# A change to a kernel

A Trainium2 kernel in Tile for eight cores. Each change is traced through the code before it is run; then its result is given, and at the end why.

## The kernel

This version passes the check below.

~~~python
from contextlib import ExitStack
import numpy as np
from concourse import bass, mybir
from concourse.masks import make_identity
BF = mybir.dt.bfloat16
F32 = mybir.dt.float32
I32 = mybir.dt.int32
ACT = mybir.ActivationFunctionType
ALU = mybir.AluOpType
AX = mybir.AxisListType
ET = mybir.EngineType
T, D = 512, 256
L = 8
N = T // L
SWEEPS = 3
S0, G0 = 1, 4
TOL = 2.0 ** -8
GROUPS = [list(range(8))]
def input_shard_spec():
    return {
        "x": (("core_a", "core_b", "hbm"), None, None),
        "cond_1024": (("core_a", "core_b", "hbm"), None),
    }
def kernel(tc, ins, outs):
    nc = tc.nc
    out = outs[0]
    x, cond = ins["x"], ins["cond_1024"]
    with ExitStack() as es:
        pool = es.enter_context(tc.sbuf_pool(name="const", bufs=1))
        sb = es.enter_context(tc.sbuf_pool(name="work", bufs=3))
        ps = es.enter_context(tc.psum_pool(name="ps", bufs=1))
        xt = pool.tile([128, 4, D], BF, name="xt")
        wx0 = pool.tile([128, 2, 1024], BF, name="wx0")
        wh0 = pool.tile([128, 2, 1024], BF, name="wh0")
        w1 = pool.tile([128, 4, 512], BF, name="w1")
        wx1 = pool.tile([128, 2, 256], BF, name="wx1")
        wh1 = pool.tile([128, 2, 256], BF, name="wh1")
        rowsA = pool.tile([128, 128], BF, name="rowsA")
        rowsB = pool.tile([128, 128], BF, name="rowsB")
        ct = pool.tile([128, 2], BF, name="ct")
        idt = pool.tile([128, 128], BF, name="idt")
        idts = pool.tile([128, 128], BF, name="idts")
        warm = pool.tile([128, 1], F32, name="warm")
        zeros = pool.tile([128, 128], BF, name="zeros")
        row = lambda a: a.rearrange("(m p) -> m p", p=128)
        nc.vector.memset(zeros[:], 0.0)
        with tc.manual_schedule(engines={ET.Pool}):
            nc.gpsimd.memset(rowsA[:], 0.0)
            nc.gpsimd.dma_start(out=rowsA[0:8, :], in_=row(ins["L0_cond_b"]))
            make_identity(nc, idt[:])
            nc.gpsimd.memset(rowsB[:], 0.0)
        with tc.manual_schedule(engines={ET.SP, ET.Activation}):
            def columns(w, n, m, e):
                cols = slice(m * 128, e * 128)
                nc.sync.dma_start(out=w[:, :, cols], in_=ins[n].rearrange("(k p) m -> p k m", p=128)[:, :, cols])
            nc.scalar.activation(warm[:], zeros[:, 0:1], ACT.Sigmoid)
            xj = x[0].rearrange("(p j) d -> p j d", j=4)
            nc.sync.dma_start(out=xt[:, 1:3], in_=xj[:, 1:3])
            columns(wx0, "L0_cond_Wx", 6, 8)
            columns(wx0, "L0_cond_Wx", 0, 2)
            columns(wx0, "L0_cond_Wx", 2, 4)
            nc.sync.dma_start(out=xt[:, 0:4:3], in_=xj[:, 0:4:3])
            columns(wx0, "L0_cond_Wx", 4, 6)
            for m in (6, 0, 2, 4):
                columns(wh0, "L0_cond_Wh", m, m + 2)
            nc.sync.dma_start(out=w1[:], in_=ins["L1_cond_w_W"].rearrange("(k p) m -> p k m", p=128))
            nc.sync.dma_start(out=wx1[:], in_=ins["L1_cond_wx_W"].rearrange("(k p) m -> p k m", p=128))
            nc.sync.dma_start(out=wh1[:], in_=ins["L1_cond_wh_W"].rearrange("(k p) m -> p k m", p=128))
        ones = pool.tile([128, 1], BF, name="ones")
        nc.gpsimd.memset(ones[:], 1.0)
        slot = lambda s: (s - S0) % L
        xT = pool.tile([128, 2, L, N], BF, name="xT")
        xW = pool.tile([128, L, 8, N], BF, name="xW")
        ind = pool.tile([128, 8, 128], BF, name="ind")
        HB, GH, CB = ([None] + [pool.tile([128, 2, N + 2], BF, name=f"{n}{p}") for p in range(1, SWEEPS + 1)]
                      for n in ("HB", "GH", "CB"))
        START, END = slice(1, N + 1), slice(2, N + 2)
        PIECES = [(0, 2), (2, 1), (3, 1), (4, 1), (5, 1), (6, 1), (7, 1)]
        Y = [pool.tile([n * N, D], BF, name=f"Y{s}") for s, n in PIECES]
        every = [pool.tile([n * N, 8, D], BF, name=f"every{s}") for s, n in PIECES]
        bA = pool.tile([128, 8], F32, name="bA")
        mx = pool.tile([1, 1], F32, name="mx")
        mxs = pool.tile([1, 8], F32, name="mxs")
        sl = lambda m: slice(m * 128, (m + 1) * 128)
        GATE = {"g": 6, "i": 0, "f": 2, "o": 4}
        def mm(dst, w, rhs):
            nc.tensor.matmul(dst, w, rhs, start=False, stop=True, skip_group_check=True)
        def inject(dst, src, w=None):
            nc.tensor.matmul(dst, idt[:] if w is None else w, src, start=True, stop=False, skip_group_check=True)
        with tc.manual_schedule(engines={ET.PE, ET.Activation, ET.DVE, ET.Pool}):
            nc.vector.tensor_copy(ind[:], idt[:, 0:8].unsqueeze(2).to_broadcast([128, 8, 128]))
            for p in range(1, SWEEPS + 1):
                nc.gpsimd.memset(CB[p][:, :, 1:2], 0.0)
            halves = lambda a: a[:].rearrange("p (c h) -> p h c", h=2)
            for h in range(2):
                nc.gpsimd.tensor_copy(halves(idts)[:, h], halves(idt)[:, 1 - h])
            ys = [pool.tile([128, 2, 2, N], BF, name=f"y{s}") for s, n in PIECES[:-1]]
            lasts = {n: pool.tile([128, 2, 2, N], BF, name=f"last_{n}") for n in ("x2", "zh", "ut")}
            for y in [*ys[1:], *lasts.values()]:
                nc.gpsimd.memset(y[:, :, 1], 0.0)
            with nc.allow_non_contiguous_dma(reason="256 values"):
                nc.gpsimd.dma_start(out=ct[:], in_=cond[0].rearrange("(k p) -> p k", p=128))
            nc.gpsimd.dma_start(out=rowsB[0:4, :], in_=row(ins["L1_cond_w_b"]))
            nc.gpsimd.dma_start(out=rowsB[4:6, :], in_=row(ins["L1_cond_wh_b"]))
            nc.gpsimd.dma_start(out=rowsB[6:8, :], in_=row(ins["L1_cond_wx_b"]))
            wt = ps.tile([128, 128], F32, name="wt", tag="o")
            for i in range(18):
                nc.tensor.matmul(wt[:], zeros[:], zeros[:], start=True, stop=True)
            tps, TURNS = {}, ((0,), (1,), (2, 3))
            def x_turn(i, tags):
                js = TURNS[i]
                if len(tags) == 1:
                    both = ps.tile([128, 2, len(js), 128], BF, name="tp", tag=tags)
                for k in range(2):
                    tps[i, k] = both[:, k] if len(tags) == 1 else ps.tile([128, len(js), 128], BF, name="tp", tag=tags[k])[:]
                    for e, j in enumerate((l + S0) % 4 for l in js):
                        nc.tensor.transpose(tps[i, k][:, e], xt[:, j, k * 128:(k + 1) * 128], (idt if j else idts)[:])
            def x_copy(eng, i, k, hss=(0, 1)):
                js = TURNS[i]
                h = slice(hss[0], hss[-1] + 1)
                dst = xT[:, k].rearrange("p (h j) c -> p h j c", j=4)[:, h, js[0]:js[-1] + 1]
                (nc.vector.tensor_copy if eng == "v" else nc.scalar.copy)(
                    dst, tps[i, k].rearrange("p j (c h) -> p h j c", h=2)[:, h])
            x_turn(0, "fo")
            x_turn(1, "zi")
            for i in range(2):
                for k in range(2):
                    x_copy("vs"[k], i, k, [0])
            for k in range(2):
                x_copy("v", 1, k, [1])
            blocks = {}
            def x_block(key, steps, ms, tag):
                blocks[key] = ps.tile([128, len(ms), len(steps), N], F32, name="pt", tag=tag), steps, ms[0]
            def x_bias(key, ms, start=True):
                pt, steps, m0 = blocks[key]
                nc.tensor.matmul(pt[:, ms[0] - m0:ms[-1] + 1 - m0], rowsA[:], ind[:, ms[0]:ms[-1] + 1, 0:len(steps) * N],
                                 start=start, stop=not start, skip_group_check=True)
            def x_part(key, ms, bias="first"):
                if bias == "first":
                    x_bias(key, ms)
                pt, steps, m0 = blocks[key]
                for k in range(2):
                    for m in ms:
                        nc.tensor.matmul(pt[:, m - m0], wx0[:, k, sl(m)], xT[:, k, steps[0]:steps[-1] + 1, :],
                                         start=(bias in ("last", "none") and k == 0 and m == ms[0]), stop=(k == 1),
                                         skip_group_check=True)
                if bias == "last":
                    x_bias(key, ms, start=False)
            def evac(eng, key, ms=None, es=None):
                pt, steps, m0 = blocks[key]
                ms, es = ms or range(m0, m0 + pt.shape[1]), es or range(len(steps))
                m, e = slice(ms[0], ms[-1] + 1), slice(es[0], es[-1] + 1)
                dst = xW[:, steps[0] + e.start:steps[0] + e.stop, m, :].rearrange("p s m c -> p m s c")
                src = pt[:, ms[0] - m0:ms[-1] + 1 - m0, e, :]
                if eng == "a":
                    for j in range(len(ms)):
                        nc.scalar.activation(dst[:, j], src[:, j], ACT.Identity, bias=bA[:, ms[j]:ms[j] + 1])
                elif eng == "b":
                    bias = bA[:, m].unsqueeze(2).unsqueeze(3).to_broadcast([128, len(ms), len(es), N])
                    nc.vector.tensor_tensor(dst, src, bias, ALU.add)
                else:
                    (nc.vector.tensor_copy if eng == "v" else nc.scalar.copy)(dst, src)
            COLS = {n: range(m, m + 2) for n, m in GATE.items()}
            IF, OG = range(0, 4), range(4, 8)
            E0, E1 = range(0, 1), range(1, 2)
            def direct(s, gates, bias="first"):
                for n in gates:
                    if (n, s) not in blocks:
                        x_block((n, s), [s], COLS[n], n)
                    x_part((n, s), COLS[n], bias)
            def beside(tick, place):
                match tick, place:
                    case 1, "o":
                        x_turn(2, "t")
                        x_part("fo1", COLS["o"], "there")
                        x_copy("s", 2, 0, [0])
                    case 1, "c":
                        x_copy("v", 2, 1, [0])
                        evac("b", "i01")
                        for n in "gifo":
                            x_block((n, 2), [2], COLS[n], n)
                            x_bias((n, 2), COLS[n])
                        direct(2, "gifo", "there")
                    case 1, "th":
                        early("o", "fo1")
                        evac("s", ("g", 2))
                        evac("s", ("i", 2))
                    case 1, "h":
                        evac("v", ("f", 2))
                        evac("v", ("o", 2))
                        evac("b", "fo1")
                    case 2, "o":
                        x_block("fo0", [0], range(2, 6), "QP")
                        x_part("fo0", range(2, 6), "none")
                    case 2, "pe":
                        direct(3, "gifo")
                        x_block("og2", [4, 5], OG, "R")
                        x_part("og2", OG, "none")
                    case 2, "so":
                        evac("s", ("g", 3))
                    case 2, "c":
                        evac("b", "fo0")
                    case 2, "th":
                        evac("s", ("i", 3))
                        evac("s", ("f", 3))
                    case 2, "h":
                        evac("v", ("o", 3))
                        evac("b", "og2", es=E0)
                        for k in range(2):
                            x_copy("v", 2, k, [1])
                    case 3, "pe":
                        x_block("if2", [4, 5], IF, "z")
                        x_part("if2", IF, "none")
                        x_block("og3", [6, 7], OG, "QP")
                        x_part("og3", OG, "none")
                    case 3, "c":
                        evac("b", "if2", es=E0)
                    case 3, "th":
                        evac("a", "og3", COLS["g"])
                    case 3, "h":
                        evac("b", "og2", es=E1)
                        evac("b", "if2", es=E1)
                    case 4, "pe":
                        x_block("if3", [6, 7], IF, "t")
                        x_part("if3", IF, "none")
                    case 4, "so":
                        evac("a", "og3", COLS["o"])
                    case 4, "u":
                        evac("b", "if3", es=E0)
                    case 5, "c":
                        evac("b", "if3", COLS["i"], E1)
                    case 6, "c":
                        evac("b", "if3", COLS["f"], E1)
                    case 5, "so":
                        for B in (*HB[1:], *GH[1:]):
                            nc.gpsimd.tensor_copy(B[:, :, 1:2], ct[:].unsqueeze(2))
            def inject_gate(n, s):
                bank = ps.tile([128, 2, N], F32, name=f"p{n}", tag=n)
                inject(bank[:], xW[:, slot(s), GATE[n]:GATE[n] + 2, :])
                return bank
            def inject_r():
                R = ps.tile([128, 2, N], F32, name="R", tag="R")
                inject(R[:], ind[:, 0:2, 0:N], rowsB[:])
                return R
            tile = lambda name: sb.tile([128, 2, N], BF, name=name)
            steps = []
            st = (None, None, None)
            for p in range(SWEEPS):
                if p > 0:
                    st = tuple(B[p][:, :, START] for B in (HB, CB, GH))
                for s in range(S0 if p == 0 else 0, L):
                    if s == L - 1:
                        new = tuple(B[p + 1][:, :, END] for B in (HB, CB, GH))
                    else:
                        new = tuple(tile(n)[:] for n in ("hn", "cn", "gn"))
                    if p == 0 and s < G0:
                        new = (new[0] if s > S0 else None, new[1], None)
                    steps.append((s, st, new, p == SWEEPS - 1, p > 0 or s >= G0))
                    st = new
            gap = {i: (B, sb.tile([128, 2, N - 1], BF, name=f"dd{i}"), sb.tile([128, 2, N - 1], BF, name=f"d2{i}"))
                   for i, B in enumerate((HB, CB, GH))}
            def gap_diff(i):
                B, dd, _ = gap[i]
                nc.vector.tensor_tensor(dd[:], B[SWEEPS - 1][:, :, 2:N + 1], B[SWEEPS][:, :, 2:N + 1], ALU.subtract)
            def gap_square(i):
                _, dd, d2 = gap[i]
                nc.vector.tensor_tensor(d2[:], dd[:], dd[:], ALU.mult)
            HELD = len(PIECES) - 3, slice(3 * N // 4, N)
            def store(eng, q, rows):
                s, n = PIECES[q]
                dst = out.rearrange("r (c s) d -> s c r d", s=L)
                for e in range(n):
                    r0, r1 = max(rows.start, e * N), min(rows.stop, (e + 1) * N)
                    eng.dma_start(out=dst[s + e, r0 - e * N:r1 - e * N], in_=every[q][r0:r1])
            def send(cc, q):
                cuts = [slice(0, N // 2), slice(N // 2, N)] if q == len(PIECES) - 1 else [slice(0, PIECES[q][1] * N)]
                incs = [cc.remote_dma_broadcast_einops(every[q][a], Y[q][a], remote_sem=cc.sems[q + i], repeat="R p d -> S p R d")
                        for i, a in enumerate(cuts)]
                for i, a in enumerate(cuts):
                    cc.wait_inc(cc.sems[q + i], incs[i], acquire=[every[q][a]])
                    if q == HELD[0]:
                        store(nc.sync, q, slice(0, HELD[1].start))
                    elif q == HELD[0] + 1:
                        store(nc.sync, q, slice(0, N // 2))
                        store(nc.sync, q, slice(N // 2, N))
                    else:
                        store(nc.sync, q, a)
            gt0 = {n: sb.tile([128, 2, 2, N], BF, name=f"s{n}01") for n in "gi"} | {n: sb.tile([128, 2, 1, N], BF, name=f"s{n}1") for n in "fo"}
            def early(n, key):
                pt, _, m0 = blocks[key]
                for j, m in enumerate(COLS[n]):
                    nc.scalar.activation(gt0[n][:, j], pt[:, m - m0], ACT.Tanh if n == "g" else ACT.Sigmoid, bias=bA[:, m:m + 1])
            x_block("g01", [0, 1], COLS["g"], "QP")
            x_block("i01", [0, 1], COLS["i"], "R")
            x_block("fo1", [1], range(2, 6), "z")
            x_part("g01", COLS["g"], "none")
            blocks["b"] = ps.tile([128, 8], F32, name="bt", tag="g")
            nc.tensor.matmul(blocks["b"][:], rowsA[:], idt[:, 0:8], start=True, stop=True)
            nc.vector.tensor_copy(bA[:], blocks["b"][:])
            for k in range(2):
                x_copy("v", 0, k, [1])
            x_part("i01", COLS["i"], "none")
            early("g", "g01")
            early("i", "i01")
            evac("b", "g01")
            x_part("fo1", COLS["f"], "none")
            early("f", "fo1")
            nt = len(steps)
            with tc.collective(replica_groups=GROUPS, shared_outs=[e[:] for e in every] + [mxs[:]], sems=len(PIECES) + 2) as cc:
                banks = x2 = pend = R = None
                copies, out_y, parts = [], [], [None, None]
                def product(dst, w, rhs):
                    for m in range(2):
                        for k in range(2):
                            mm(dst[:, m], w(k, m), rhs[:, k])
                RX, RG = (lambda k, m: w1[:, k, sl(m)]), (lambda k, m: w1[:, 2 + k, sl(m)])
                ZX, ZG = (lambda k, m: w1[:, k, sl(2 + m)]), (lambda k, m: w1[:, 2 + k, sl(2 + m)])
                QG, PX = (lambda k, m: wh1[:, k, sl(m)]), (lambda k, m: wx1[:, k, sl(m)])
                def emit_y(s):
                    q = next((i for i, (a, n) in enumerate(PIECES) if a + n - 1 == s), None)
                    if q is None:
                        return
                    n = PIECES[q][1]
                    if s == L - 2:
                        tp = [ps.tile([128, 128], BF, name=f"tpo{k}", tag="ft"[k])[:] for k in range(2)]
                    else:
                        tp_all = ps.tile([128, D], BF, name="tpo", tag="t")
                        tp = [tp_all[:, k * 128:(k + 1) * 128] for k in range(2)]
                    for k in range(2):
                        nc.tensor.transpose(tp[k], ys[q][:, k], idt[:])
                    if s == L - 2:
                        return [lambda eng, k=k: eng(Y[q][:, k * 128:(k + 1) * 128], tp[k][0:n * N]) for k in range(2)] + [lambda: send(cc, q)]
                    def copy(eng):
                        eng(Y[q][:], tp_all[0:n * N])
                        send(cc, q)
                    copies.append(copy)
                for tick in range(nt):
                    gru = tick > 0 and steps[tick - 1][4]
                    s, (h, c, _), (hn, cn, _), _, _ = steps[tick]
                    gt = {}
                    for n in "gifo":
                        beside(tick, n)
                        if h is None:
                            gt[n] = gt0[n][:, :, tick if n in "gi" else 0]
                            continue
                        product(banks[n], lambda k, m: wh0[:, k, sl(GATE[n] + m)], h)
                        gt[n] = tile(f"s{n}")[:]
                        nc.scalar.activation(gt[n], banks[n][:], ACT.Tanh if n == "g" else ACT.Sigmoid)
                    beside(tick, "pe")
                    beside(tick, "so")
                    if pend is not None:
                        pend()
                        pend = None
                    if c is None:
                        nc.vector.tensor_tensor(cn, gt["i"], gt["g"], ALU.mult)
                    else:
                        t1, t2 = tile("t1"), tile("t2")
                        nc.vector.tensor_tensor(t1[:], gt["i"], gt["g"], ALU.mult)
                        nc.vector.tensor_tensor(t2[:], gt["f"], c, ALU.mult)
                        if out_y:
                            out_y.pop()()
                        nc.vector.tensor_tensor(cn, t1[:], t2[:], ALU.add)
                    beside(tick, "c")
                    if gru:
                        s1, (_, _, g), (_, _, gn), emit, _ = steps[tick - 1]
                        if R is None:
                            R = inject_r()
                        product(R, RX, x2)
                        QP = ps.tile([128, 4, N], F32, name="QP", tag="QP")
                        if tick == nt - 1:
                            for part in parts:
                                product(R, RG, part)
                            P = ps.tile([128, 2, N], F32, name="P", tag="g")
                            inject(QP[:, 0:2], ind[:, 4:6, 0:N], rowsB[:])
                            product(QP, QG, g)
                        else:
                            P = QP[:, 2:4]
                            inject(QP[:], ind[:, 4:8, 0:N], rowsB[:])
                            product(QP[:, 2:4], PX, x2)
                            if g is not None:
                                product(R, RG, g)
                                product(QP, QG, g)
                        Z = ps.tile([128, 2, N], F32, name="Z", tag="z")
                        inject(Z[:], ind[:, 2:4, 0:N], rowsB[:])
                        product(Z, ZX, x2)
                        if g is not None:
                            product(Z, ZG, g)
                        if tick > 1 and steps[tick - 2][3]:
                            emit_y(steps[tick - 2][0])
                        if tick == nt - 1:
                            inject(P[:], ind[:, 6:8, 0:N], rowsB[:])
                            product(P, PX, x2)
                        beside(tick, "z")
                        rr = tile("rr")
                        nc.scalar.activation(rr[:], R[:], ACT.Sigmoid)
                        R = None
                    if hn is not None:
                        th = tile("th")
                        nc.scalar.activation(th[:], cn, ACT.Tanh)
                    beside(tick, "th")
                    if gru:
                        z = tile("z")
                        nc.scalar.activation(z[:], Z[:], ACT.Sigmoid)
                        while copies and tick < nt - 1:
                            copies.pop()(nc.scalar.copy)
                        rq = tile("rq")
                        nc.vector.tensor_tensor(rq[:], rr[:], QP[:, 0:2], ALU.mult)
                    def add_rq():
                        mm(P[:], idt[:], rq[:])
                    if tick + 1 < nt:
                        banks = {n: (blocks[n, tick + 1][0][:, :, 0, :] if (n, tick + 1) in blocks else None) if tick < 3 else inject_gate(n, steps[tick + 1][0]) for n in "gifo"}
                    if gru:
                        add_rq()
                        R = inject_r()
                    while copies:
                        copies.pop()(nc.vector.tensor_copy)
                    if hn is not None:
                        nc.vector.tensor_tensor(hn, gt["o"], th[:], ALU.mult)
                    if steps[tick][4] and tick < nt - 1:
                        x2n = tile("x2")
                        nc.vector.tensor_tensor(x2n[:, :], xT[:, :, slot(s), :], hn, ALU.add)
                    beside(tick, "h")
                    if gru:
                        tm = tile("tm")
                        nc.scalar.activation(tm[:], P[:], ACT.Tanh)
                        u = tile("u")
                        nc.vector.tensor_scalar(u[:], z[:], -1.0, 1.0, ALU.mult, ALU.add)
                        beside(tick, "u")
                        zh = None if g is None else tile("zh")
                        if g is not None:
                            nc.vector.tensor_tensor(zh[:], z[:], g, ALU.mult)
                        def pend(u=u, tm=tm, zh=zh, gn=gn, x2=x2, s1=s1, emit=emit):
                            if zh is None:
                                nc.vector.tensor_tensor(gn, u[:], tm[:], ALU.mult)
                                return
                            ut = tile("ut")
                            nc.vector.tensor_tensor(ut[:], u[:], tm[:], ALU.mult)
                            parts[:] = zh, ut
                            if not emit:
                                nc.vector.tensor_tensor(gn, zh[:], ut[:], ALU.add)
                                return
                            q = [i for i, (a, n) in enumerate(PIECES) if a <= s1][-1]
                            y = ys[q][:, :, s1 - PIECES[q][0]]
                            if s1 < L - 2:
                                nc.vector.tensor_tensor(gn, zh[:], ut[:], ALU.add)
                                out_y.append(lambda: nc.vector.tensor_tensor(y, x2[:, :], gn, ALU.add))
                            else:
                                xz = tile("xz")
                                nc.vector.tensor_tensor(xz[:], x2[:, :], zh[:], ALU.add)
                                nc.vector.tensor_tensor(gn, zh[:], ut[:], ALU.add)
                                nc.vector.tensor_tensor(y, xz[:], ut[:], ALU.add)
                    if steps[tick][4] and tick < nt - 1:
                        x2 = x2n
                pend()
                _, (_, _, g), (h, _, gn), _, _ = steps[-1]
                xs = xT[:, :, slot(L - 1), :]
                x2, zh, ut = (lasts[n][:, :, 0] for n in ("x2", "zh", "ut"))
                nc.vector.tensor_tensor(x2, xs, h, ALU.add)
                P, Q, Z = (ps.tile([128, 2, N], F32, name=n, tag=t) for n, t in (("P", "o"), ("Q", "QP"), ("Z", "z")))
                rr, z, rq, tm, u = (tile(n) for n in ("rr", "z", "rq", "tm", "u"))
                product(R, RX, xs)
                inject(Z[:], ind[:, 2:4, 0:N], rowsB[:])
                product(Z, ZX, xs)
                product(R, RX, h)
                inject(Q[:], ind[:, 4:6, 0:N], rowsB[:])
                product(R, RG, parts[0])
                inject(P[:], ind[:, 6:8, 0:N], rowsB[:])
                product(R, RG, parts[1])
                nc.scalar.activation(rr[:], R[:], ACT.Sigmoid)
                product(Z, ZX, h)
                product(Q, QG, g)
                halves = emit_y(L - 2)
                product(Z, ZG, g)
                halves[0](nc.scalar.copy)
                nc.scalar.activation(z[:], Z[:], ACT.Sigmoid)
                product(P, PX, xs)
                product(P, PX, h)
                gap_diff(0)
                gap_diff(1)
                nc.vector.tensor_tensor(rq[:], rr[:], Q[:], ALU.mult)
                halves[1](nc.vector.tensor_copy)
                halves[2]()
                yt = [ps.tile([128, 128], F32, name=f"yt{k}", tag="gi"[k]) for k in range(2)]
                for k in range(2):
                    nc.tensor.matmul(yt[k][:], lasts["x2"][:, k], idt[:], start=True, stop=False, skip_group_check=True)
                mm(P[:], idt[:], rq[:])
                nc.scalar.activation(tm[:], P[:], ACT.Tanh)
                nc.vector.tensor_scalar(u[:], z[:], -1.0, 1.0, ALU.mult, ALU.add)
                nc.vector.tensor_tensor(zh, z[:], g, ALU.mult)
                for k in range(2):
                    mm(yt[k][:], lasts["zh"][:, k], idt[:])
                nc.vector.tensor_tensor(ut, u[:], tm[:], ALU.mult)
                gap_square(1)
                for k in range(2):
                    mm(yt[k][:], lasts["ut"][:, k], idt[:])
                nc.vector.tensor_tensor(gn, zh, ut, ALU.add)
                gap_square(0)
                nc.vector.tensor_copy(Y[-1][:, 0:128], yt[0][0:N])
                nc.scalar.copy(Y[-1][:, 128:], yt[1][0:N])
                store(nc.scalar, *HELD)
                send(cc, len(PIECES) - 1)
                gap_diff(2)
                gap_square(2)
                sums = ps.tile([1, 3, N - 1], F32, name="sums", tag="t")
                for i in range(3):
                    for k in range(2):
                        nc.tensor.matmul(sums[:, i], ones[:], gap[i][2][:, k], start=(k == 0), stop=(k == 1), skip_group_check=True)
                nc.vector.tensor_reduce(mx[:], sums[:], AX.XY, ALU.max)
                inc = cc.remote_dma_broadcast_einops(mxs[:], mx[:], remote_sem=cc.sems[-1], repeat="R p f -> S p (R f)")
                cc.wait_inc(cc.sems[-1], inc, acquire=[mxs[:]])
            top = pool.tile([1, 1], F32, name="top")
            nc.vector.tensor_reduce(top[:], mxs[:], AX.X, ALU.max)
            v = nc.values_load(top[0:1, 0:1].bitcast(I32), min_val=0, max_val=2 ** 31 - 1)
            with tc.If(v > int(np.float32(D * TOL ** 2).view(np.int32)), preferred_fallthrough_block=False):
                xo = pool.tile([128, 2, T], BF, name="xo")
                wo = pool.tile([128, 8, T], BF, name="wo")
                yo = pool.tile([128, 2, T], BF, name="yo")
                for s in range(L):
                    nc.vector.tensor_copy(xo[:].rearrange("p k (c s) -> p s k c", s=L)[:, s], xT[:, :, slot(s)])
                    nc.vector.tensor_copy(wo[:].rearrange("p m (c s) -> p s m c", s=L)[:, s], xW[:, slot(s)])
                one = lambda name, n=2: pool.tile([128, n, 1], BF, name=name)
                h, c, g = one("h1"), one("c1"), one("g1")
                nc.vector.tensor_copy(h[:], HB[1][:, :, 1:2])
                nc.vector.tensor_copy(g[:], HB[1][:, :, 1:2])
                nc.vector.memset(c[:], 0.0)
                xi, wi, gs, gg, t1, t2, th, x2, fu, rq, tm, dl, yi = (
                    one(f"o{i}", n) for i, n in enumerate((2, 8, 6, 2, 2, 2, 2, 2, 4, 2, 2, 2, 2)))
                with tc.For_i(0, T, 1) as i:
                    nc.vector.tensor_copy(xi[:], xo[:, :, bass.ds(i, 1)])
                    nc.vector.tensor_copy(wi[:], wo[:, :, bass.ds(i, 1)])
                    A = ps.tile([128, 8, 1], F32, name="A", tag="i")
                    inject(A[:], wi[:])
                    for m in range(8):
                        for k in range(2):
                            mm(A[:, m], wh0[:, k, sl(m)], h[:, k])
                    nc.scalar.activation(gs[:], A[:, 0:6], ACT.Sigmoid)
                    nc.scalar.activation(gg[:], A[:, 6:8], ACT.Tanh)
                    nc.vector.tensor_tensor(t1[:], gs[:, 0:2], gg[:], ALU.mult)
                    nc.vector.tensor_tensor(t2[:], gs[:, 2:4], c[:], ALU.mult)
                    nc.vector.tensor_tensor(c[:], t1[:], t2[:], ALU.add)
                    nc.scalar.activation(th[:], c[:], ACT.Tanh)
                    nc.vector.tensor_tensor(h[:], gs[:, 4:6], th[:], ALU.mult)
                    nc.vector.tensor_tensor(x2[:], xi[:], h[:], ALU.add)
                    G = ps.tile([128, 8, 1], F32, name="G", tag="R")
                    inject(G[:], ind[:, :, 0:1], rowsB[:])
                    for m in range(2):
                        for k in range(2):
                            mm(G[:, 4 + m], wh1[:, k, sl(m)], g[:, k])
                            mm(G[:, 6 + m], wx1[:, k, sl(m)], x2[:, k])
                            for j in (m, 2 + m):
                                mm(G[:, j], w1[:, k, sl(j)], x2[:, k])
                                mm(G[:, j], w1[:, 2 + k, sl(j)], g[:, k])
                    nc.scalar.activation(fu[:], G[:, 0:4], ACT.Sigmoid)
                    nc.vector.tensor_tensor(rq[:], fu[:, 0:2], G[:, 4:6], ALU.mult)
                    mm(G[:, 6:8], idt[:], rq[:])
                    nc.scalar.activation(tm[:], G[:, 6:8], ACT.Tanh)
                    nc.vector.tensor_tensor(dl[:], g[:], tm[:], ALU.subtract)
                    nc.vector.tensor_tensor(dl[:], dl[:], fu[:, 2:4], ALU.mult)
                    nc.vector.tensor_tensor(g[:], tm[:], dl[:], ALU.add)
                    nc.vector.tensor_tensor(yi[:], x2[:], g[:], ALU.add)
                    nc.vector.tensor_copy(yo[:, :, bass.ds(i, 1)], yi[:])
                again = [pool.tile([128, 8, D], BF, name=f"again{j}") for j in range(4)]
                for j in range(4):
                    tp = ps.tile([128, D], BF, name="tp2", tag="t")
                    for k in range(2):
                        nc.tensor.transpose(tp[:, k * 128:(k + 1) * 128], yo[:, k, j * 128:(j + 1) * 128], idt[:])
                    nc.scalar.copy(xt[:, j], tp[:])
                with tc.collective(replica_groups=GROUPS, shared_outs=[a[:] for a in again], sems=4) as cc:
                    for j in range(4):
                        inc = cc.remote_dma_broadcast_einops(again[j][:], xt[:, j], remote_sem=cc.sems[j], repeat="R p d -> S p R d")
                        cc.wait_inc(cc.sems[j], inc, acquire=[again[j][:]])
                        nc.sync.dma_start(out=out.rearrange("r (j p) d -> j p r d", j=4)[j], in_=again[j][:])
~~~

## The check

Each version is built for the chip and then run in the instruction-level simulator with its race detector on. The run must end, and the outputs must be finite and agree with the reference within bounds. A version can fail by a data race, a semaphore race, a deadlock, NaN or inf, wrong values, a read of memory that it has not written, or a refusal by the build. The simulator fills memory that was never written with NaN and refuses most reads of bytes that still belong to an earlier tile. Tile gives a tile its slot at its first write; tiles of one tag take their slots in the order in which the code first writes them, while other ready work may be reordered; a deadlock over slots is found when the kernel is built.

## Change 1, to the kernel above

~~~diff
--- before.py
+++ after.py
@@ -35,7 +35,7 @@
         w1 = pool.tile([128, 4, 512], BF, name="w1")
         wx1 = pool.tile([128, 2, 256], BF, name="wx1")
         wh1 = pool.tile([128, 2, 256], BF, name="wh1")
-        rowsA = pool.tile([128, 128], BF, name="rowsA")
+        rowsA = pool.tile([8, 128], BF, name="rowsA")
         rowsB = pool.tile([128, 128], BF, name="rowsB")
         ct = pool.tile([128, 2], BF, name="ct")
         idt = pool.tile([128, 128], BF, name="idt")
@@ -45,14 +45,16 @@
         row = lambda a: a.rearrange("(m p) -> m p", p=128)
         nc.vector.memset(zeros[:], 0.0)
         with tc.manual_schedule(engines={ET.Pool}):
-            nc.gpsimd.memset(rowsA[:], 0.0)
-            nc.gpsimd.dma_start(out=rowsA[0:8, :], in_=row(ins["L0_cond_b"]))
             make_identity(nc, idt[:])
+            halves = lambda a: a[:].rearrange("p (c h) -> p h c", h=2)
+            for h in range(2):
+                nc.gpsimd.tensor_copy(halves(idts)[:, h], halves(idt)[:, 1 - h])
             nc.gpsimd.memset(rowsB[:], 0.0)
         with tc.manual_schedule(engines={ET.SP, ET.Activation}):
             def columns(w, n, m, e):
                 cols = slice(m * 128, e * 128)
                 nc.sync.dma_start(out=w[:, :, cols], in_=ins[n].rearrange("(k p) m -> p k m", p=128)[:, :, cols])
+            nc.scalar.dma_start(out=rowsA[:], in_=row(ins["L0_cond_b"]))
             nc.scalar.activation(warm[:], zeros[:, 0:1], ACT.Sigmoid)
             xj = x[0].rearrange("(p j) d -> p j d", j=4)
             nc.sync.dma_start(out=xt[:, 1:3], in_=xj[:, 1:3])
@@ -65,7 +67,6 @@
                 columns(wh0, "L0_cond_Wh", m, m + 2)
             nc.sync.dma_start(out=w1[:], in_=ins["L1_cond_w_W"].rearrange("(k p) m -> p k m", p=128))
             nc.sync.dma_start(out=wx1[:], in_=ins["L1_cond_wx_W"].rearrange("(k p) m -> p k m", p=128))
-            nc.sync.dma_start(out=wh1[:], in_=ins["L1_cond_wh_W"].rearrange("(k p) m -> p k m", p=128))
         ones = pool.tile([128, 1], BF, name="ones")
         nc.gpsimd.memset(ones[:], 1.0)
         slot = lambda s: (s - S0) % L
@@ -91,9 +92,6 @@
             nc.vector.tensor_copy(ind[:], idt[:, 0:8].unsqueeze(2).to_broadcast([128, 8, 128]))
             for p in range(1, SWEEPS + 1):
                 nc.gpsimd.memset(CB[p][:, :, 1:2], 0.0)
-            halves = lambda a: a[:].rearrange("p (c h) -> p h c", h=2)
-            for h in range(2):
-                nc.gpsimd.tensor_copy(halves(idts)[:, h], halves(idt)[:, 1 - h])
             ys = [pool.tile([128, 2, 2, N], BF, name=f"y{s}") for s, n in PIECES[:-1]]
             lasts = {n: pool.tile([128, 2, 2, N], BF, name=f"last_{n}") for n in ("x2", "zh", "ut")}
             for y in [*ys[1:], *lasts.values()]:
@@ -103,6 +101,7 @@
             nc.gpsimd.dma_start(out=rowsB[0:4, :], in_=row(ins["L1_cond_w_b"]))
             nc.gpsimd.dma_start(out=rowsB[4:6, :], in_=row(ins["L1_cond_wh_b"]))
             nc.gpsimd.dma_start(out=rowsB[6:8, :], in_=row(ins["L1_cond_wx_b"]))
+            nc.gpsimd.dma_start(out=wh1[:], in_=ins["L1_cond_wh_W"].rearrange("(k p) m -> p k m", p=128))
             wt = ps.tile([128, 128], F32, name="wt", tag="o")
             for i in range(18):
                 nc.tensor.matmul(wt[:], zeros[:], zeros[:], start=True, stop=True)
@@ -121,27 +120,37 @@
                 dst = xT[:, k].rearrange("p (h j) c -> p h j c", j=4)[:, h, js[0]:js[-1] + 1]
                 (nc.vector.tensor_copy if eng == "v" else nc.scalar.copy)(
                     dst, tps[i, k].rearrange("p j (c h) -> p h j c", h=2)[:, h])
+            blocks = {}
+            def x_block(key, steps, ms, tag):
+                blocks[key] = ps.tile([128, len(ms), len(steps), N], F32, name="pt", tag=tag), steps, ms[0]
+            def x_bias(key, ms, start=True):
+                pt, steps, m0 = blocks[key]
+                nc.tensor.matmul(pt[:, ms[0] - m0:ms[-1] + 1 - m0], rowsA[:], ind[0:8, ms[0]:ms[-1] + 1, 0:len(steps) * N],
+                                 start=start, stop=not start, skip_group_check=True)
+            COLS = {n: range(m, m + 2) for n, m in GATE.items()}
+            IF, OG = range(0, 4), range(4, 8)
+            E0, E1 = range(0, 1), range(1, 2)
+            x_block("g01", [0, 1], COLS["g"], "QP")
+            x_block("i01", [0, 1], COLS["i"], "R")
+            x_block("fo1", [1], range(2, 6), "t")
+            x_bias("g01", COLS["g"])
+            x_bias("fo1", range(2, 6))
             x_turn(0, "fo")
             x_turn(1, "zi")
+            x_bias("i01", COLS["i"])
             for i in range(2):
                 for k in range(2):
                     x_copy("vs"[k], i, k, [0])
             for k in range(2):
                 x_copy("v", 1, k, [1])
-            blocks = {}
-            def x_block(key, steps, ms, tag):
-                blocks[key] = ps.tile([128, len(ms), len(steps), N], F32, name="pt", tag=tag), steps, ms[0]
-            def x_bias(key, ms, start=True):
-                pt, steps, m0 = blocks[key]
-                nc.tensor.matmul(pt[:, ms[0] - m0:ms[-1] + 1 - m0], rowsA[:], ind[:, ms[0]:ms[-1] + 1, 0:len(steps) * N],
-                                 start=start, stop=not start, skip_group_check=True)
-            def x_part(key, ms, bias="first"):
+            def x_part(key, ms, bias="first", es=None):
                 if bias == "first":
                     x_bias(key, ms)
                 pt, steps, m0 = blocks[key]
+                es = es or range(len(steps))
                 for k in range(2):
                     for m in ms:
-                        nc.tensor.matmul(pt[:, m - m0], wx0[:, k, sl(m)], xT[:, k, steps[0]:steps[-1] + 1, :],
+                        nc.tensor.matmul(pt[:, m - m0, es[0]:es[-1] + 1], wx0[:, k, sl(m)], xT[:, k, steps[es[0]]:steps[es[-1]] + 1, :],
                                          start=(bias in ("last", "none") and k == 0 and m == ms[0]), stop=(k == 1),
                                          skip_group_check=True)
                 if bias == "last":
@@ -152,17 +161,11 @@
                 m, e = slice(ms[0], ms[-1] + 1), slice(es[0], es[-1] + 1)
                 dst = xW[:, steps[0] + e.start:steps[0] + e.stop, m, :].rearrange("p s m c -> p m s c")
                 src = pt[:, ms[0] - m0:ms[-1] + 1 - m0, e, :]
-                if eng == "a":
-                    for j in range(len(ms)):
-                        nc.scalar.activation(dst[:, j], src[:, j], ACT.Identity, bias=bA[:, ms[j]:ms[j] + 1])
-                elif eng == "b":
+                if eng == "b":
                     bias = bA[:, m].unsqueeze(2).unsqueeze(3).to_broadcast([128, len(ms), len(es), N])
                     nc.vector.tensor_tensor(dst, src, bias, ALU.add)
                 else:
                     (nc.vector.tensor_copy if eng == "v" else nc.scalar.copy)(dst, src)
-            COLS = {n: range(m, m + 2) for n, m in GATE.items()}
-            IF, OG = range(0, 4), range(4, 8)
-            E0, E1 = range(0, 1), range(1, 2)
             def direct(s, gates, bias="first"):
                 for n in gates:
                     if (n, s) not in blocks:
@@ -171,66 +174,69 @@
             def beside(tick, place):
                 match tick, place:
                     case 1, "o":
-                        x_turn(2, "t")
+                        x_turn(2, "z")
+                        x_copy("s", 2, 0, [0])
                         x_part("fo1", COLS["o"], "there")
-                        x_copy("s", 2, 0, [0])
+                        early("o", "fo1")
                     case 1, "c":
                         x_copy("v", 2, 1, [0])
-                        evac("b", "i01")
                         for n in "gifo":
                             x_block((n, 2), [2], COLS[n], n)
                             x_bias((n, 2), COLS[n])
                         direct(2, "gifo", "there")
                     case 1, "th":
-                        early("o", "fo1")
                         evac("s", ("g", 2))
                         evac("s", ("i", 2))
                     case 1, "h":
                         evac("v", ("f", 2))
                         evac("v", ("o", 2))
-                        evac("b", "fo1")
+                        evac("v", "i01")
                     case 2, "o":
                         x_block("fo0", [0], range(2, 6), "QP")
                         x_part("fo0", range(2, 6), "none")
                     case 2, "pe":
+                        blocks["b"] = ps.tile([128, 8], F32, name="bt", tag="g")
+                        nc.tensor.matmul(blocks["b"][:], rowsA[:], idt[0:8, 0:8], start=True, stop=True)
+                        nc.vector.tensor_copy(bA[:], blocks["b"][:])
                         direct(3, "gifo")
-                        x_block("og2", [4, 5], OG, "R")
-                        x_part("og2", OG, "none")
+                        x_block(4, [4], range(8), "R")
+                        x_part(4, range(8), "none")
                     case 2, "so":
                         evac("s", ("g", 3))
                     case 2, "c":
-                        evac("b", "fo0")
+                        evac("v", "fo1")
                     case 2, "th":
                         evac("s", ("i", 3))
                         evac("s", ("f", 3))
                     case 2, "h":
                         evac("v", ("o", 3))
-                        evac("b", "og2", es=E0)
+                        evac("b", "fo0")
+                        evac("b", 4, OG)
+                    case 3, "pe":
+                        x_block(5, [5], range(8), "QP")
+                        x_part(5, range(8), "none")
+                    case 3, "so":
                         for k in range(2):
-                            x_copy("v", 2, k, [1])
-                    case 3, "pe":
-                        x_block("if2", [4, 5], IF, "z")
-                        x_part("if2", IF, "none")
-                        x_block("og3", [6, 7], OG, "QP")
-                        x_part("og3", OG, "none")
+                            x_copy("s", 2, k, [1])
+                        x_block(6, [6], range(8), "t")
+                        x_part(6, range(8))
                     case 3, "c":
-                        evac("b", "if2", es=E0)
+                        evac("b", 4, IF)
                     case 3, "th":
-                        evac("a", "og3", COLS["g"])
+                        evac("s", 6, OG)
                     case 3, "h":
-                        evac("b", "og2", es=E1)
-                        evac("b", "if2", es=E1)
-                    case 4, "pe":
-                        x_block("if3", [6, 7], IF, "t")
-                        x_part("if3", IF, "none")
+                        evac("b", 5, OG)
+                    case 4, "c":
+                        evac("b", 5, IF)
                     case 4, "so":
-                        evac("a", "og3", COLS["o"])
-                    case 4, "u":
-                        evac("b", "if3", es=E0)
+                        evac("s", 6, IF)
+                    case 4, "z":
+                        x_block(7, [7], range(8), "t")
+                        x_part(7, range(8), "none")
                     case 5, "c":
-                        evac("b", "if3", COLS["i"], E1)
+                        evac("b", 7, OG)
                     case 6, "c":
-                        evac("b", "if3", COLS["f"], E1)
+                        evac("b", 7, IF)
                     case 5, "so":
                         for B in (*HB[1:], *GH[1:]):
                             nc.gpsimd.tensor_copy(B[:, :, 1:2], ct[:].unsqueeze(2))
@@ -288,22 +294,17 @@
             gt0 = {n: sb.tile([128, 2, 2, N], BF, name=f"s{n}01") for n in "gi"} | {n: sb.tile([128, 2, 1, N], BF, name=f"s{n}1") for n in "fo"}
             def early(n, key):
                 pt, _, m0 = blocks[key]
-                for j, m in enumerate(COLS[n]):
-                    nc.scalar.activation(gt0[n][:, j], pt[:, m - m0], ACT.Tanh if n == "g" else ACT.Sigmoid, bias=bA[:, m:m + 1])
-            x_block("g01", [0, 1], COLS["g"], "QP")
-            x_block("i01", [0, 1], COLS["i"], "R")
-            x_block("fo1", [1], range(2, 6), "z")
-            x_part("g01", COLS["g"], "none")
-            blocks["b"] = ps.tile([128, 8], F32, name="bt", tag="g")
-            nc.tensor.matmul(blocks["b"][:], rowsA[:], idt[:, 0:8], start=True, stop=True)
-            nc.vector.tensor_copy(bA[:], blocks["b"][:])
+                m = COLS[n][0] - m0
+                nc.scalar.activation(gt0[n][:], pt[:, m:m + 2], ACT.Tanh if n == "g" else ACT.Sigmoid)
+            for e in (E0, E1):
+                x_part("g01", COLS["g"], "there", e)
+            early("g", "g01")
             for k in range(2):
                 x_copy("v", 0, k, [1])
-            x_part("i01", COLS["i"], "none")
-            early("g", "g01")
+            x_part("i01", COLS["i"], "there")
             early("i", "i01")
-            evac("b", "g01")
-            x_part("fo1", COLS["f"], "none")
+            evac("v", "g01")
+            x_part("fo1", COLS["f"], "there")
             early("f", "fo1")
             nt = len(steps)
             with tc.collective(replica_groups=GROUPS, shared_outs=[e[:] for e in every] + [mxs[:]], sems=len(PIECES) + 2) as cc:
~~~

### Trace

1. Hunks in order.
- `rowsA` shrinks from [128,128] to [8,128]; its memset and Pool DMA go.
- The `idts` copies and `halves` move up behind `make_identity`, on Pool.
- `rowsA` is loaded by `nc.scalar.dma_start`.
- The `wh1` load moves from sync to gpsimd, after the `rowsB` loads.
- `x_block`, `x_bias` and the COLS/IF/OG/E0/E1 names move up. Blocks g01 (tag QP), i01 (R) and fo1 (now t, was z) are declared and biased early.
- `x_part` gains `es`; `evac` loses "a".
- `beside`: turn 2 goes to tag z, bt (tag g) goes to tick 2, and og2/if2/og3/if3 become blocks 4 (R), 5 (QP), 6 (t) and 7 (t), with new evacuation places.
- `early` becomes one activation without bias; the first parts are "there".

2. Operands of the [8,128] `rowsA`. `row(ins["L0_cond_b"])` is 1024 values as 8 rows of 128, so the DMA fills every byte and the removed memset guarded nothing still read. Each reader now contracts over 8: `rowsA[:]` with `ind[0:8, ...]`, and `rowsA[:]` with `idt[0:8, 0:8]`. Both operands start at partition 0. `ind[p,m,c]` is 1 where p == m, so row m of the bias lands in block m. The K=8 matmul uses row group 0, which the K=128 matmuls into the same bank also use, so the PSUM warning about disjoint row tiles does not describe this pair. No stale reader of 128 rows remains.

3. Could the scalar-queue load be a cast? The Trainium skill's DMA page ties casting to the GpSimd queue, and `rowsA` is BF. The weights and `x` reach BF tiles through `nc.sync`, so those inputs are already bf16. The dtype of the bias input is not printed, and biases were loaded only on gpsimd so far. This stays a residual risk; no printed line shows a different dtype. `wh1` on gpsimd is legal either way, and its first reader, `product(QP, QG, g)`, comes ticks later.

4. Are names defined before use? `halves` is defined in the first Pool block, and its later reassignment comes from `emit_y(L - 2)`. `idts` is written after `idt` on Pool; its reader is turn 2, where (3+1)%4 = 0. `early` is defined before the tick loop calls `beside`. COLS precedes its first `x_block`. No caller passes "a" to `evac` any more.

5. Early blocks, by bank. g01 is [128,2,2,64] F32, 1024 B, in QP. `x_bias("g01")` has start=True and writes all 256 columns. `x_part(..., "there", E0)` then writes `pt[:, m - m0, 0:1]` with start False, from `xT[:, k, 0:1]`; E1 does column half 1 from slot 1. Bits are set everywhere, so both accumulate. fo1's bias covers m 2 to 5 (256 columns), and f is added now, o in tick 1. i01 is the same in R. Were the xT slots written? Turn 0 with h=0 gives slot 0, turn 1 gives slot 1, both copied before the parts. `early` reads `pt[:, m:m+2]` with m = 0 for g, i and f, and 4-2 = 2 for o. The shapes [128,2,2,64] and [128,2,1,64] match `gt0`.

6. Is `gt0["o"]` read before it is written? At tick 0 `hn` is None, because s = S0, and f is not read since c is None. At tick 1 `beside(1, "o")` runs `early("o", "fo1")` ahead of `gt["o"]`'s use in `hn`. Written first.

7. Tag t. Order: fo1, block 6, block 7, then the `emit_y` tiles. fo1's last reader is `evac("v", "fo1")` at tick 2 "c"; block 6's first write is tick 3 "so". Block 6 is read at tick 3 "th" (OG) and tick 4 "so" (IF); block 7 is first written at tick 4 "z", and `beside(tick, "z")` sits inside `if gru`. `steps[3]` is s = 4 = G0, so gru holds at tick 4. Block 7 is read at ticks 5 and 6 "c". No reader follows its successor's first write.

8. Tag z: tps[1,0], turn 2, then Z. Turn 1's copies all precede tick 1. Turn 2 is [128,2,2,128] BF, 1024 B; its last reads are the two `x_copy("s", 2, k, [1])` at tick 3 "so". Z first appears at tick 4. In order.

9. Tag R: i01, block 4, R. `evac("v", "i01")` is tick 1 "h"; block 4 is tick 2 "pe", 8*64*4 = 2048 B, exactly one bank. It is evacuated at tick 2 "h" and tick 3 "c"; `inject_r` first runs at tick 4. QP: g01 is evacuated before the loop, fo0 is written at tick 2 "o" and read at tick 2 "h", block 5 is written at tick 3 "pe" and read at tick 3 "h" and tick 4 "c"; the gru QP follows "c" in tick 4.

10. Tag g with bt moved. (g,2) is last read by the gate activation in tick 2's loop. bt is written at "pe" and read by the `bA` copy before `direct(3, ...)` writes (g,3). PE waits on DVE there; that DVE copy waits only on bt's matmul and stands ahead of tick 2's multiplications on DVE. No cycle forms. The i, f and o blocks of step 3 likewise follow their gate reads.

11. Is `bA` written before its readers? The users of "b" are fo0 and block 4 (tick 2 "h" onward), 5 and 7. All follow tick 2 "pe".

12. Bias exactly once? g01, i01, fo1, (n,2), (n,3) and 6 receive it in PSUM and leave by plain copies ("v"/"s"). fo0, 4, 5 and 7 are "none" and leave by "b". In the "none" blocks the first matmul has start=True and clears the bank's bits; the others overwrite, then accumulate for k = 1. No block is doubled or missed.

13. xT and xW by slot. Slot 4 (turn 0, h=1) and slot 5 (turn 1, h=1) are copied before the loop; 6 and 7 at tick 3 "so", just ahead of block 6. xW slot 4 is wanted by `inject_gate` at tick 3 after "th": OG from tick 2, IF from tick 3 "c". Slot 5 at tick 4: OG tick 3, IF tick 4 "c". Slot 6 at tick 5: done at tick 4 "so". Slot 7 (s = 0) at tick 6: OG tick 5 "c", IF tick 6 "c". Slots 0 to 3 get all eight columns for later sweeps: slot 0 from g01, i01 and fo0; slot 1 from g01, i01 and fo1.

14. Does an evacuation meet the recurrent product? (g,2), (i,2) at tick 1 "th" and (f,2), (o,2) at tick 1 "h" precede tick 2's products in code order; the (n,3) evacuations end at tick 2 "h", ahead of tick 3. Tile orders the same-tile accesses, across engines included.

15. Operand limits. Block 6's bias moves 8*64 = 512 columns into one bank. ScalarE and VectorE read PSUM and write SBUF; Pool touches no PSUM. SBUF shrinks, if at all.

16. Weighing: no fault was found. The riskiest new access is block 7 taking bank t from block 6 within tick 4, closed by `evac("s", 6, IF)` at "so" ahead of `x_block(7, ...)` at "z". The remaining doubt is the unseen dtype of the bias on the scalar queue. The forecast is that the version passes.

Verdict before the run: it passes the check (chance of passing: 87 in 100).

### Result

The version passed the check.

## Why change 1 passed

A near version read memory that it had not written, or went out of bounds:

~~~text
concourse.bass_interp.WorkerFailure: Worker process crashed during simulation: 1 (exit code 1), 2 (exit code 1), 3 (exit code 1), 4 (exit code 1), 5 (exit code 1), 6 (exit code 1), 7 (exit code 1), 8 (exit code 1)
Worker 1 raised RuntimeError: Attempt to read data for sbuf tensor xT_146 (id: 20) accessed memory that's uninitialized
(The other workers' errors are in this exception's `raised`, and on stderr.)
~~~

From that version to this one:

~~~diff
--- before.py
+++ after.py
@@ -216,9 +216,9 @@
                         x_block(5, [5], range(8), "QP")
                         x_part(5, range(8), "none")
-                        x_block(6, [6], range(8), "t")
-                        x_part(6, range(8))
                     case 3, "so":
                         for k in range(2):
                             x_copy("s", 2, k, [1])
+                        x_block(6, [6], range(8), "t")
+                        x_part(6, range(8))
                     case 3, "c":
                         evac("b", 4, IF)
~~~

Block 6 could most easily have broken on its moving operand. `x_part(6, range(8))` reads `xT[:, k, 6:7]`. Slot 6 is turn 2, h = 1, first of its two columns, because `x_copy` writes `[:, h, js[0]:js[-1] + 1]` in the `(h j)` view, and 1·4 + 2 = 6. Only `x_copy("s", 2, k, [1])` writes it; the tick 1 copies with `[0]` write slots 2 and 3.

In the passing version that copy loop stands at `case 3, "so"` directly above `x_block(6, ...)` and `x_part(6, range(8))`, so the matmul is ordered after the copies.

The near version issued block 6 at `case 3, "pe"`. In the tick loop `beside(tick, "pe")` comes before `beside(tick, "so")`, so the read preceded its only writer and no dependency on that writer existed. Its message, "sbuf tensor xT_146 ... uninitialized", names that tensor; the slot is 6, since only block 6 moved and it reads no other slot of `xT`.

The deciding rule comes from the code and the message: Tile orders a read after writes already traced, not after a later one. The kernel before the change kept it by copying at tick 2 `"h"`, before `og3` read slots 6 and 7 at tick 3. Block 7, at tick 4 `"z"`, comes later still.

The trace in hindsight. Step 13 decided it: "6 and 7 at tick 3 "so", just ahead of block 6" is the order whose reversal crashed the near version. Step 16 ranked block 7's reuse of tag t as riskiest, while the near version's fault was block 6's read of `xT`; step 13 had nevertheless closed that read. Step 3's open doubt, the bias dtype on the scalar queue, is settled for this build and simulator by the pass; the dtype itself is not printed. Step 2's reading of the K=8 and K=128 matmuls in one bank is an argument the simulator pass does not settle for a chip.

To carry over. When a change moves projection blocks and the copies that fill their operand between places of one tick, list each block's slots and check that the copy writing them is issued earlier in the code, including the order of the places within the tick.
